# A change to a kernel

A Trainium2 kernel in raw Bass. Each change is traced through the code before it is run; then its result is given, and at the end why.

## The inputs

From the reference program:

~~~python
kernel_name = 'mk_prb_d2_jaxref_r8_e8c3ec'
~~~

The reference program's inputs, by name, type and shape:

~~~text
L0_attn_x: float32 [8, 512, 128]
L0_attn_W_qkv: float32 [384, 128]
L0_attn_W_o: float32 [128, 128]
L0_attn_log_gamma: float32 [16]
L0_ffn_Wqkv: float32 [6, 128, 3072]
L0_ffn_q_scale: float32 [6, 64]
L0_ffn_k_scale: float32 [6, 64]
L0_ffn_Wo: float32 [6, 1024, 128]
L0_ffn_ln_g: float32 [6, 128]
L0_ffn_ln_b: float32 [6, 128]
L0_ffn_W1: float32 [6, 128, 682]
L0_ffn_b1: float32 [6, 682]
L0_ffn_W2: float32 [6, 341, 128]
L0_ffn_b2: float32 [6, 128]
L1_attn_wq_w: float32 [128, 128]
L1_attn_wq_b: float32 [128]
L1_attn_wk_w: float32 [128, 128]
L1_attn_wk_b: float32 [128]
L1_attn_wv_w: float32 [128, 128]
L1_attn_wv_b: float32 [128]
L1_attn_wo_w: float32 [128, 128]
L1_attn_wo_b: float32 [128]
L1_ffn_W_fc: float32 [512, 128]
L1_ffn_ln_w: float32 [512]
L1_ffn_ln_b: float32 [512]
L1_ffn_W_proj: float32 [128, 512]
~~~

## The kernel

This version passes the check below. Parts that the changes do not touch are left out, as marked.

~~~python
import concourse.bass as bass
from concourse import mybir
from contextlib import ExitStack
import numpy as np
FP32 = mybir.dt.float32
BF16 = mybir.dt.bfloat16
F32R = mybir.dt.float32r
ALU = mybir.AluOpType
ACT = mybir.ActivationFunctionType
AX = mybir.AxisListType
D = 128
SEQS = 8
L = 512
TOK = SEQS * L
CH = 512
TILE = 128
TPS = L // TILE
HEADS = 16
DK = D // HEADS
SLOT = 32
SPLIT = 3
MROW = SPLIT * DK
QUADS = HEADS * SLOT // 128
LN_EPS = 1e-5
FIRST = 1
DEPTH = 6
DH = 64
INNER = HEADS * DH
PAIRS = HEADS // 2
WIN = 32
WPT = TILE // WIN
HID = 341
HT = 3
HW = [128, 128, HID - 256]
MLP = 512
MT = MLP // 128
def stand_alone(engine, passed):
    engine.sem_inc(passed, 1)
def layernorm_stage(nc, ps, sem, tag, src, dst, ones, eps, src2=None):
    with ExitStack() as c:
        sq = c.enter_context(nc.sbuf_tensor(f"sq_{tag}", [128, TOK], FP32))
# ... lines 42 to 49 left out
        with nc.Block() as block:
# ... lines 51 to 62 left out
            def _(dve):
                if src2 is not None:
                    with dve.Fori(0, SEQS) as i:
                        nc.vector.tensor_tensor(src(i), src(i), src2(i), ALU.add).then_inc(summed, 1)
                with dve.Fori(0, SEQS) as i:
                    dve.wait_ge(mean_done, i + 1)
                    nc.vector.tensor_tensor(dst(i), src(i), ps[:, bass.ds(i * CH, CH)],
                                            ALU.subtract).then_inc(centered, 1)
# ... lines 71 to 77 left out
            @block.scalar
            def _(act):
                with act.Fori(0, SEQS) as i:
                    act.wait_ge(centered, i + 1)
                    nc.scalar.activation(sq[:, bass.ds(i * CH, CH)], dst(i), ACT.Square).then_inc(squared, 1)
                with act.Fori(0, SEQS) as i:
                    act.wait_ge(var_done, i + 1)
                    nc.scalar.activation(sd[:, bass.ds(i * CH, CH)], ps[:, bass.ds(i * CH, CH)], ACT.Sqrt,
                                         bias=eps[:, 0:1]).then_inc(std_done, 1)
def retention_stage(nc, ps, sem, w, xn, xr, eps):
# ... lines 88 to 218 stand in the diff
                def link(ins):
# ... lines 220 to 299 stand in the diff
            return c.enter_context(nc.sbuf_tensor(f"sm_{name}", shape, dt))
        LEAD = 8
        STEPS = QUADS * TPS
        TOTAL = SEQS * STEPS
        RING = 3
        ROWS = SPLIT * DK
        ST_ORDER = (2, 3, 0, 1)
        ITEMS = {-21: ("rows", 0), -19: ("rows", 1), -17: ("rows", 2), -15: ("rows", 3), -7: ("values", 0),
                 -4: ("maxima", 0), 0: ("maxima", 1), 4: ("maxima", 2), 8: ("maxima", 3),
                 6: ("across", 0), 10: ("across", 1), 14: ("across", 2), 18: ("across", 3),
                 21: ("back", 0), 23: ("out", 0)}
        items, count = {}, {}
        for u in range(-21, TOTAL + 24):
            for rel, (what, k) in ITEMS.items():
                b, rest = divmod(u - rel, STEPS)
# ... lines 315 to 319 left out
        wv = sb("wv", [128, 128])
        bv = sb("bv", [128, 128])
        wo = sb("wo", [128, 128])
# ... lines 323 to 331 left out
        vp = sb("vp", [128, 2, TPS, HEADS, SLOT])
        pt = sb("pt", [128, RING, 4, L])
        yt = sb("yt", [128, 2, L])
# ... lines 335 to 337 left out
        loaded = sem("sm_loaded")
# ... lines 339 to 341 left out
        item_done = sem("sm_item_done")
# ... lines 343 to 348 left out
        scores_done = sem("sm_scores_done")
# ... lines 350 to 355 left out
        v_ready = sem("sm_v_ready")
        y_read = sem("sm_y_read")
# ... lines 358 to 360 left out
        out_read = sem("sm_out_read")
        unit = pt[0:4, :, :, :].rearrange("p a r l -> p (a r l)")[:, 0:2 * QUADS * L]
        PM = [ps[:, j * CH:(j + 1) * CH] for j in range(RING)]
        PS = [ps[:, (RING + j) * CH:(RING + j + 1) * CH] for j in range(RING)]
        PY = ps[:, 6 * CH:7 * CH]
        PI = ps[:, 7 * CH:8 * CH]
        ROWS_AT = slice(MROW, 128, SLOT)
        order = [items[u] for u in sorted(items)]
        def emptied(engine, n):
            what, b, k = order[n]
# ... lines 371 to 382 left out
        def place(u):
            b, k = divmod(u, STEPS)
            return b, k // TPS, k % TPS
        with nc.Block() as block:
            @block.sync
            def _(sp):
# ... lines 389 to 395 left out
                def rows(b, t):
                    if b:
                        sp.wait_ge(rows_loaded[t], 12 * 16 * b)
                    for half, places in ((hi, ((0, 1), (0, 2))[t]), (lo, ((2,), (1,))[t])):
                        sp.wait_ge((lo_ready if half is lo else hi_ready), 2 * b + t + 1)
                        if b >= 2 and half is hi:
                            sp.wait_ge(keyed_done, 4 * STEPS * (b - 1))
                        for r in range(4):
                            for cc in places:
                                at = r * SLOT + cc * DK
                                sp.dma_start((qs, ks)[t][at:at + DK, b % 2, :, :].bitcast(FP32),
                                             half[r * 32:(r + 1) * 32, t, :].bitcast(FP32)
                                             ).then_inc(rows_loaded[t], 16)
# ... lines 409 to 481 left out
                def score(m, r):
                    b, g, i = place(m)
                    n = 4 * m + r
                    if g == i == r == 0:
                        for t in range(2):
                            pe.wait_ge(rows_loaded[t], 12 * 16 * (b + 1))
                    if n >= RING:
                        pe.wait_ge(max_done, n + 1 - RING)
                    at = slice(r * SLOT, r * SLOT + ROWS)
                    nc.tensor.matmul(PM[n % RING], qs[at, b % 2, g, i * TILE:(i + 1) * TILE], ks[at, b % 2, g, :],
                                     start=True, stop=True).then_inc(scores_done, 1)
# ... lines 493 to 502 left out
                def weigh(u):
                    b, g, j = place(u)
                    pe.wait_ge(exp_done, 4 * (u + 1))
                    if j == 0:
                        pe.wait_ge(y_read, b * QUADS + g)
                        if g == 0:
                            pe.wait_ge(v_ready, b + 1)
                    for r in range(4):
                        last = nc.tensor.matmul(PY[r * SLOT:(r + 1) * SLOT, :], vp[:, b % 2, j, 4 * g + r, :],
                                                pt[:, u % RING, r, :], start=(j == 0), stop=(j == TPS - 1))
                    last.then_inc(pv_done, 1)
# ... lines 514 to 636 left out
        def sb(name, shape, dt=FP32):
            return c.enter_context(nc.sbuf_tensor(f"tr_{name}", shape, dt))
# ... lines 639 to 644 left out
        wo = sb("wo", [128, PAIRS, 128])
# ... lines 646 to 649 left out
        lng = sb("lng", [128, 1])
        lnb = sb("lnb", [128, 1])
        qks = sb("qks", [128, 2, DH])
        base = sb("base", [128, 4, TPS, DH])
# ... lines 654 to 656 left out
        pick = sb("pick", [32, 2, CH], F32R)
# ... lines 658 to 667 left out
        qt = sb("qt", [128, PAIRS, TILE])
        kt = sb("kt", [128, PAIRS, WIN + L])
# ... lines 670 to 674 left out
        rr = sb("rr", [128, 2, PAIRS])
# ... lines 676 to 692 left out
        whi_ready = [sem(f"tr_whi_ready_{i}") for i in "qkv"]
        wlo_ready = [sem(f"tr_wlo_ready_{i}") for i in "qkv"]
# ... lines 695 to 736 left out
        x_ready = sem("tr_x_ready")
        PS = [ps[:, 0:CH], ps[:, CH:2 * CH]]
# ... lines 739 to 752 left out
        turns, use = [], {}
# ... lines 754 to 802 left out
        def bank(turn):
            return PT[use[turn] % 2]
# ... lines 805 to 1056 left out
                def output(h):
                    emptied(pe, ("wo", h))
                    pe.wait_ge(ot_ready, 4 * h + 4)
                    if h % (2 * SEQS) == 0:
                        pe.wait_ge(wo_loaded, 16 * (h // (2 * SEQS) + 1))
                    for a in range(PAIRS):
                        last = nc.tensor.matmul(bank(("wo", h))[:, 0:2 * TILE], wo[:, a, :], ot[:, a, :],
                                                start=(a == 0), stop=(a == PAIRS - 1))
                    last.then_inc(turn_done, 1)
# ... lines 1066 to 1162 left out
                def sum_squares(n, i):
                    if i == 0 and n >= 2:
                        dve.wait_ge(newton, 4 * (n - 1))
                    dve.wait_ge(sq_done, 4 * n + 2 * i + 2)
                    nc.vector.tensor_reduce(ss[:, n % 2, i, :],
                                            sqr[:, 2 * i:2 * i + 2, :].rearrange("p a (h d) -> p (a h) d", d=DH),
                                            AX.X, ALU.add).then_inc(ss_done, 1)
# ... lines 1170 to 1192 left out
                def residual(h):
                    dve.wait_ge(turn_done, use[("wo", h)] + 1)
                    cols = slice(h % (2 * SEQS) * 2 * TILE, (h % (2 * SEQS) + 1) * 2 * TILE)
                    nc.vector.tensor_tensor(xa[:, cols], xa[:, cols], bank(("wo", h))[:, 0:2 * TILE],
                                            ALU.add).then_inc(xb_ready, 1)
# ... lines 1198 to 1259 left out
                def square(n, i):
                    act.wait_ge(qk_done, 4 * n + i + 1)
                    if i % 2 == 0 and n:
                        act.wait_ge(ss_done, 2 * n - 1 + i // 2)
                    nc.scalar.activation(sqr[:, i, :], PK[i % 2], ACT.Square).then_inc(sq_done, 1)
# ... lines 1265 to 1396 left out
def mlp_stage(nc, ps, sem, w, xn, xr, xcat, ones4, eps):
    with ExitStack() as c:
        def sb(name, shape, dt=FP32):
            return c.enter_context(nc.sbuf_tensor(f"ml_{name}", shape, dt))
# ... lines 1401 to 1410 left out
        loaded = sem("ml_loaded")
# ... lines 1412 to 1414 left out
        w_ready = sem("ml_w_ready")
# ... lines 1416 to 1425 left out
        out_done = sem("ml_out_done")
        out_read = sem("ml_out_read")
        stored = sem("ml_stored")
        act_passed = sem("ml_act_passed")
        def bank(k):
            return ps[:, k * CH:(k + 1) * CH]
        from_first = (centered, gelu_done, out_read, std_done)
        with nc.Block() as block:
# ... lines 1434 to 1477 left out
            def _(dve):
                steps = [0]
                def link(ins):
                    steps[0] += 1
                    ins.then_inc(prep, 1)
                    dve.wait_ge(prep, steps[0])
# ... lines 1484 to 1513 left out
            def _(act):
# ... lines 1515 to 1518 left out
                with act.Fori(0, SEQS // 2) as i2:
                    for par in range(2):
# ... lines 1521 to 1527 left out
                        for j in range(MT):
# ... lines 1529 to 1531 left out
                            nc.scalar.activation(h, h, ACT.Identity, bias=lnb[:, j:j + 1]).then_inc(affine_done, 1)
def program(nc, w, out):
    ctx = ExitStack()
    with ctx:
        def sem(name):
            return ctx.enter_context(nc.semaphore(name))
        def sb(name, shape, dt=FP32):
            return ctx.enter_context(nc.sbuf_tensor(name, shape, dt))
# ... lines 1540 to 1542 left out
        eps = sb("eps", [128, 1])
        ident = sb("ident", [128, 128])
        ps = ctx.enter_context(nc.psum_tensor("ps", [128, 8 * CH], FP32))
# ... lines 1546 to 1551 left out
        with ExitStack() as part:
            xr = part.enter_context(nc.sbuf_tensor("xr", [128, TOK], FP32))
            with nc.Block() as block:
                @block.sync
                def _(sp):
                    sp.dma_start(xr[:, :], w["x"]).then_inc(x_loaded, 16)
# ... lines 1558 to 1564 left out
            layernorm_stage(nc, ps, sem, "a", plain(xr), plain(xa), ones, eps)
            retention_stage(nc, ps, sem, w, plain(xa), plain(xr), eps)
            with nc.Block() as block:
                @block.sync
                def _(sp):
                    sp.dma_start(kept, xr[:, :]).then_inc(x_kept, 16)
                    sp.wait_ge(x_kept, 16)
        transformer_stage(nc, ps, sem, w, xa, ones, eps, ident)
        with ExitStack() as part:
            xr = part.enter_context(nc.sbuf_tensor("xr2", [128, TOK], FP32))
            with nc.Block() as block:
                @block.sync
                def _(sp):
                    sp.dma_start(xr[:, :], kept).then_inc(x_back, 16)
                    sp.wait_ge(x_back, 16)
            layernorm_stage(nc, ps, sem, "b", plain(xr), plain(xa), ones, eps, src2=plain(xa))
            softmax_stage(nc, ps, sem, w, plain(xa), plain(xr), ident)
            mlp_stage(nc, ps, sem, w, plain(xa), plain(xr), out, ones4, eps)
# ... lines 1583 to 1590 stand in the diff
    i, j = (np.arange(128) % WIN)[:, None], np.arange(2 * WIN)[None, :]
    seen = (j >= i) & (j <= i + WIN)
    first = seen & ((j >= WIN) | (np.arange(128) >= WIN)[:, None])
    m = np.stack([np.where(first, 0.0, -1e30), np.where(seen, 0.0, -1e30)], 1)
    t["c_mask"] = np.ascontiguousarray(np.tile(m, (1, 1, PAIRS))).astype(bf)
    p = np.zeros((32, 2, PAIRS, 2 * WIN), f)
    for e in range(2):
        for hp in range(PAIRS):
            p[e * PAIRS + hp, e, hp] = 1.0
# ... lines 1600 to 1608 left out
    sc = np.concatenate([sc, sc], -1).astype(f)
    sgn = np.where(np.arange(DH) < DH // 2, -1, 1).astype(f)
    tb = np.stack([np.cos(fr) * sc * f(8.0), np.sin(fr) * sc * sgn * f(8.0), np.cos(fr) / sc, np.sin(fr) / sc * sgn])
    t["c_xpos"] = np.ascontiguousarray(tb.reshape(4, TPS, 128, DH).transpose(2, 0, 1, 3).astype(f))
    hh = DK // 2
    inv = (f(1.0) / f(10000.0) ** (np.arange(hh, dtype=f) / f(hh))).astype(f)
    ang = pos[:, None] * inv[None, :]
    rt = np.zeros((DK, 4, L), f)
    for k, s in ((0, f(DK ** -0.5)), (2, f(1.0))):
# ... lines 1618 to 1645 stand in the diff
    w["tr_wqkv"] = np.concatenate([qkv[:, :, 0:2], qkv[:, :, 2:3, place]], 2).reshape(DEPTH * D, 3 * INNER)
    wo = f["L0_ffn_Wo"].reshape(DEPTH, HEADS, DH, D)[:, place]
    w["tr_wo"] = np.ascontiguousarray(wo.reshape(DEPTH, PAIRS, 128, D).transpose(0, 2, 1, 3)
                                      ).reshape(DEPTH * 128, PAIRS * D)
    w["tr_w1"] = f["L0_ffn_W1"].reshape(DEPTH * D, 2 * HID)
    w2 = np.zeros((DEPTH, HT * 128, D), np.float32)
    w2[:, :HID] = f["L0_ffn_W2"]
    w["tr_w2"] = np.ascontiguousarray(w2.reshape(DEPTH, HT, 128, D).transpose(0, 2, 1, 3)).reshape(DEPTH * 128, HT * D)
    b1 = np.zeros((DEPTH, 2, HT * 128), np.float32)
# ... lines 1655 to 1691 left out
~~~

## The check

Each version is built for the chip and then run in the instruction-level simulator with its race detector on. The run must end, and the outputs must be finite and agree with the reference within bounds. A version can fail by a data race, a semaphore race, a deadlock, NaN or inf, wrong values, a read of memory that it has not written, or a refusal by the build. The simulator fills memory that was never written with NaN and refuses most reads of bytes that still belong to an earlier tile. The race detector takes semaphore waits and drains, with what follows from them, as order. Queue order serves between TensorE's matmuls and transposes, except in the row-tile case below; on another engine it does not order a compute instruction's write after an earlier compute instruction's read, whatever the distance. It also counts as data races, when nothing orders them, two engines on one PSUM bank and 32-partition quadrant, reads included; two matmuls from different row tiles of one tiling mode into one bank and quadrant; and two Pool instructions in which different Q7 cores both read or both write the same 16 partitions, the cores being counted from each operand's start partition. A wait on an engine's compute instruction covers its earlier compute instructions. Most reads of SBUF or PSUM bytes last written under another tensor's name are refused, padding included.

## Change 1, to the kernel above

~~~diff
--- before.py
+++ after.py
@@ -88,131 +88,254 @@
     with ExitStack() as c:
         def sb(name, shape, dt=FP32):
             return c.enter_context(nc.sbuf_tensor(f"ret_{name}", shape, dt))
-        wq = sb("wq", [128, 512])
-        wk = sb("wk", [128, 512])
-        wkc = sb("wkc", [128, 128])
-        wv = sb("wv", [128, 512])
-        wo = sb("wo", [128, QUADS, 128])
+        HALF = 64
+        CHUNKS = L // HALF
+        PASSES = 4
+        TOTAL = SEQS * PASSES
+        wq = sb("wq", [128, 128])
+        wkv = sb("wkv", [128, 256])
+        wo = sb("wo", [128, 128])
         small = sb("small", [128, HEADS])
-        gam = sb("gam", [128, HEADS])
-        lag = sb("lag", [128, L])
-        decay = sb("decay", [128, HEADS, L])
-        xcur = sb("xcur", [128, L])
-        qt = sb("qt", [128, QUADS, L], F32R)
-        kt = sb("kt", [128, QUADS, L], F32R)
-        rest = sb("rest", [128, 2 * QUADS, L])
-        split = sb("split", [128, 2, 2])
-        vp = sb("vp", [128, TPS, 512])
+        gam = sb("gam", [128, HEADS + 1])
+        lng = sb("lng", [128, HEADS + 1])
+        lag = sb("lag", [128, HALF])
+        seen = sb("seen", [128, HALF])
+        ahead = sb("ahead", [128, HALF])
+        left = sb("left", [128, 1])
+        pick = sb("pick", [128, 4])
+        blocks = sb("blocks", [128, 128])
+        decay = sb("decay", [128, 4, 4, HALF])
+        qdec = sb("qdec", [128, HALF])
+        kdec = sb("kdec", [128, HEADS])
+        over = sb("over", [128, 1])
+        q = sb("q", [128, 2, L])
+        qd = sb("qd", [128, 2, L])
+        kz = sb("kz", [128, 2, 4, L])
+        kv = sb("kv", [128, 2, TPS, 256])
         ksq = sb("ksq", [128, TPS, 128])
         krs = sb("krs", [128, TPS, HEADS])
-        at = sb("at", [128, 2, TPS, L])
-        yt = sb("yt", [128, QUADS, L])
+        kg = sb("kg", [128, TPS, HEADS])
+        kd = sb("kd", [128, TPS, 128])
+        vz = sb("vz", [128, 2, TPS, 4, 4, 4, DK])
+        at = sb("at", [128, 3, 2, CH])
+        state = sb("state", [128, CHUNKS - 1, 128])
+        held = sb("held", [128, 2, CHUNKS - 1, 128])
+        y = sb("y", [128, TPS, 2, HALF])
+        po = sb("po", [128, L])
         loaded = sem("ret_loaded")
         prep = sem("ret_prep")
-        w_ready = sem("ret_w_ready")
         neg_ready = sem("ret_neg_ready")
         exp_ready = sem("ret_exp_ready")
         gamma_ready = sem("ret_gamma_ready")
         ln_ready = sem("ret_ln_ready")
-        power_ready = sem("ret_power_ready")
-        decay_ready = sem("ret_decay_ready")
-        x_ready = sem("ret_x_ready")
-        proj_done = sem("ret_proj_done")
-        qk_read = sem("ret_qk_read")
-        qk_ready = sem("ret_qk_ready")
+        power_done = sem("ret_power_done")
+        tables_ready = sem("ret_tables_ready")
+        w_ready = sem("ret_w_ready")
+        vz_zeroed = sem("ret_vz_zeroed")
+        item_done = sem("ret_item_done")
+        kv_read = sem("ret_kv_read")
+        q_read = sem("ret_q_read")
+        k_read = sem("ret_k_read")
         ksq_done = sem("ret_ksq_done")
         ksum_done = sem("ret_ksum_done")
         kstd_done = sem("ret_kstd_done")
         krs_done = sem("ret_krs_done")
-        v_ready = sem("ret_v_ready")
+        kg_ready = sem("ret_kg_ready")
+        kd_ready = sem("ret_kd_ready")
+        vz_ready = sem("ret_vz_ready")
+        qd_ready = sem("ret_qd_ready")
         scores_done = sem("ret_scores_done")
-        weights_done = sem("ret_weights_done")
-        y_done = sem("ret_y_done")
+        at_ready = sem("ret_at_ready")
+        weighed = sem("ret_weighed")
+        crossed = sem("ret_crossed")
+        state_done = sem("ret_state_done")
+        held_ready = sem("ret_held_ready")
         y_read = sem("ret_y_read")
-        out_done = sem("ret_out_done")
         out_read = sem("ret_out_read")
-        PQ = [ps[:, 0:CH], ps[:, CH:2 * CH]]
-        PS = [ps[:, (2 + j) * CH:(3 + j) * CH] for j in range(TPS)]
-        PY = ps[:, 6 * CH:7 * CH]
-        PO = ps[:, 7 * CH:8 * CH]
-        NQK = 2 * QUADS
-        UNITS = NQK + 2 * TPS
-        from_first = (ksq_done, out_read, v_ready, weights_done, y_read)
+        added = sem("ret_added")
+        PS = [ps[:, j * CH:(j + 1) * CH] for j in range(4)]
+        PY = [ps[:, (4 + f) * CH:(5 + f) * CH] for f in range(2)]
+        PG = [ps[:, (6 + g) * CH:(7 + g) * CH] for g in range(2)]
+        LOADS = 16 * 11
+        order, use = [], {}
+        for u in range(-PASSES, TOTAL + 2):
+            b, p = divmod(u, PASSES)
+            if p == 0 and b + 1 < SEQS:
+                order += [("kv", b + 1, 0), ("kv", b + 1, 1)]
+            if p == 1 and b + 1 < SEQS:
+                order.append(("q", b + 1, 0))
+            if p == 1 and b >= 1:
+                order.append(("out", b - 1, 0))
+            if p == 2 and b + 1 < SEQS:
+                order.append(("k", b + 1, 0))
+            if p == 3 and b + 1 < SEQS:
+                order += [("state", b + 1, 0), ("state", b + 1, 1)]
+        for n, item in enumerate(order):
+            use[item] = n
+        def bank(*item):
+            return PG[use[item] % 2]
+        def emptied(pe, *item):
+            n = use[item] - 2
+            if n < 0:
+                return
+            what, b, k = order[n]
+            if what == "kv":
+                pe.wait_ge(kv_read, 2 * b + k + 1)
+            elif what == "q":
+                pe.wait_ge(q_read, b + 1)
+            elif what == "k":
+                pe.wait_ge(k_read, b + 1)
+            elif what == "state":
+                pe.wait_ge(state_done, (CHUNKS - 1) * (b + 1) - k)
+            else:
+                pe.wait_ge(out_read, b + 1)
+        def place(u):
+            b, p = divmod(u, PASSES)
+            return b, p // 2, p % 2
         with nc.Block() as block:
             @block.sync
             def _(sp):
-                for counter in from_first:
-                    sp.sem_inc(counter, FIRST)
-                sp.dma_start(wq[:, :], w["ret_wq"]).then_inc(loaded, 16)
-                sp.dma_start(wkc[:, :], w["ret_wk"]).then_inc(loaded, 16)
-                sp.dma_start(wv[:, :], w["ret_wv"]).then_inc(loaded, 16)
-                sp.dma_start(wo[:, :, :], w["ret_wo"]).then_inc(loaded, 16)
-                sp.dma_start(gam[:, :], w["log_gamma"].partition_broadcast(128)).then_inc(loaded, 16)
-                sp.dma_start(lag[:, :], w["c_lag"]).then_inc(loaded, 16)
-                sp.dma_start(split[:, :, :], w["c_split"]).then_inc(loaded, 16)
+                for dst, name in ((gam[:, HEADS:HEADS + 1], "ret_lgp"), (lag[:, :], "c_lag"), (left[:, :], "c_left"),
+                                  (ahead[:, :], "c_ahead"), (wq[:, :], "ret_wq"), (wkv[:, :], "ret_wkv"),
+                                  (seen[:, :], "c_seen"), (pick[:, :], "c_quad"), (blocks[:, :], "c_blocks"),
+                                  (wo[:, :], "ret_wo")):
+                    sp.dma_start(dst, w[name]).then_inc(loaded, 16)
+                sp.dma_start(gam[:, 0:HEADS], w["log_gamma"].partition_broadcast(128)).then_inc(loaded, 16)
             @block.gpsimd
             def _(pool):
-                nc.gpsimd.tensor_copy(xcur[:, :], xn(0)).then_inc(x_ready, 1)
-                pool.wait_ge(power_ready, 1)
-                nc.gpsimd.affine_select(out=decay[:, :, :], in_=decay[:, :, :], compare_op=ALU.is_ge, fill=0.0,
-                                        base=0, pattern=[[0, HEADS], [1, L]],
-                                        channel_multiplier=-1).then_inc(decay_ready, 1)
-                with pool.Fori(1, SEQS) as b:
-                    pool.wait_ge(proj_done, b * UNITS)
-                    nc.gpsimd.tensor_copy(xcur[:, :], xn(b)).then_inc(x_ready, 1)
+                def decayed_q(b):
+                    pool.wait_ge(q_read, b + 1)
+                    if b >= 2:
+                        pool.wait_ge(crossed, b - 1)
+                    nc.gpsimd.tensor_tensor(qd[:, b % 2, :].rearrange("p (c t) -> p c t", t=HALF),
+                                            q[:, b % 2, :].rearrange("p (c t) -> p c t", t=HALF),
+                                            qdec[:, :].unsqueeze(1).broadcast_to([128, CHUNKS, HALF]),
+                                            ALU.mult).then_inc(qd_ready, 1)
+                def decayed_k(b):
+                    pool.wait_ge(kg_ready, b + 1)
+                    if b:
+                        pool.wait_ge(item_done, use[("state", b - 1, 1)] + 1)
+                    for t in range(TPS):
+                        last = nc.gpsimd.tensor_tensor(kd[:, t, :].rearrange("p (h d) -> p h d", d=DK),
+                                                       kv[:, b % 2, t, 0:128].rearrange("p (h d) -> p h d", d=DK),
+                                                       kg[:, t, :].unsqueeze(2).broadcast_to([128, HEADS, DK]),
+                                                       ALU.mult)
+                    last.then_inc(kd_ready, 1)
+                def diagonal(b):
+                    pool.wait_ge(state_done, (CHUNKS - 1) * (b + 1))
+                    if b >= 2:
+                        pool.wait_ge(crossed, b - 1)
+                    nc.gpsimd.tensor_tensor(held[:, b % 2, :, :], state[:, :, :],
+                                            blocks[:, :].unsqueeze(1).broadcast_to([128, CHUNKS - 1, 128]),
+                                            ALU.mult).then_inc(held_ready, 1)
+                def residual(b):
+                    pool.wait_ge(out_read, b + 1)
+                    nc.gpsimd.tensor_tensor(xr(b), xr(b), po[:, :], ALU.add).then_inc(added, 1)
+                pool.wait_ge(tables_ready, 1)
+                for u in range(-PASSES, TOTAL + 2):
+                    b, p = divmod(u, PASSES)
+                    if p == 1 and b + 1 < SEQS:
+                        decayed_q(b + 1)
+                    if p == 1 and 0 <= b < SEQS:
+                        diagonal(b)
+                    if p == 2 and b + 1 < SEQS:
+                        decayed_k(b + 1)
+                    if p == 2 and 0 <= b - 1 < SEQS:
+                        residual(b - 1)
+                residual(SEQS - 1)
             @block.tensor
             def _(pe):
-                def score(b, h):
-                    g, r = h // 4, SLOT * (h % 4)
-                    for j in range(TPS):
-                        pe.wait_ge(weights_done, ((b * HEADS + h) * TPS + (0 if h == 0 else j + 1 - TPS)) + FIRST)
-                        t0 = min(j * TILE, L - 2 * TILE)
-                        nc.tensor.matmul(PS[j][:, 0:L - t0], kt[r:r + SLOT, g, j * TILE:(j + 1) * TILE],
-                                         qt[r:r + SLOT, g, t0:L], start=True, stop=True).then_inc(scores_done, 1)
-                def weigh(b, h):
-                    g, r = h // 4, SLOT * (h % 4)
-                    if h % 4 == 0:
-                        pe.wait_ge(y_read, b * QUADS + g + FIRST)
-                    for j in range(TPS):
-                        pe.wait_ge(weights_done, (b * HEADS + h) * TPS + (j + 1) + FIRST)
-                        last = nc.tensor.matmul(PY[r:r + SLOT, j * TILE:L], vp[:, j, h * SLOT:(h + 1) * SLOT],
-                                                at[:, h % 2, j, 0:L - j * TILE],
-                                                start=(j == 0), stop=(j == TPS - 1))
-                    last.then_inc(y_done, 1)
-                pe.wait_ge(w_ready, SPLIT)
-                with pe.Fori(0, SEQS) as b:
-                    pe.wait_ge(x_ready, b + 1)
-                    for u in range(UNITS):
-                        if u == 0:
-                            pe.wait_ge(ksq_done, b * TPS + FIRST)
-                        elif u == 1:
-                            pe.wait_ge(v_ready, b * TPS + FIRST)
-                        elif u < NQK + 2:
-                            pe.wait_ge(qk_read, b * NQK + (u - 1))
-                        else:
-                            pe.wait_ge((ksq_done, v_ready)[u % 2], b * TPS + (u - NQK) // 2 + FIRST)
-                        if u < NQK:
-                            g = u // 2
-                            nc.tensor.matmul(PQ[u % 2], (wq, wk)[u % 2][:, g * 128:(g + 1) * 128], xcur[:, :],
-                                             start=True, stop=True).then_inc(proj_done, 1)
-                        else:
-                            t = (u - NQK) // 2
-                            rhs, n = ((wkc, 128), (wv, 512))[u % 2]
-                            nc.tensor.matmul(PQ[u % 2][:, 0:n], xcur[:, t * TILE:(t + 1) * TILE], rhs[:, :],
-                                             start=True, stop=True).then_inc(proj_done, 1)
-                    pe.wait_ge(v_ready, b * TPS + TPS + FIRST)
-                    pe.wait_ge(qk_ready, b * NQK + NQK)
-                    score(b, 0)
-                    for h in range(1, HEADS):
-                        score(b, h)
-                        weigh(b, h - 1)
-                    weigh(b, HEADS - 1)
-                    pe.wait_ge(y_read, b * QUADS + QUADS + FIRST)
-                    pe.wait_ge(out_read, b + FIRST)
-                    for g in range(QUADS):
-                        last = nc.tensor.matmul(PO, wo[:, g, :], yt[:, g, :],
-                                                start=(g == 0), stop=(g == QUADS - 1))
-                    last.then_inc(out_done, 1)
+                def score(u):
+                    b, tp, rp = place(u)
+                    pe.wait_ge(k_read, b + 1)
+                    if u >= 2:
+                        pe.wait_ge(at_ready, 2 * (u - 1))
+                    for i in range(4):
+                        for t in range(2):
+                            for f in range(2):
+                                for rr in range(2):
+                                    r = slice(32 * (2 * rp + rr), 32 * (2 * rp + rr) + 32)
+                                    t0 = (2 * tp + t) * TILE + f * HALF
+                                    last = nc.tensor.matmul(
+                                        PS[2 * rp + rr][f * HALF:(f + 1) * HALF, (4 * t + i) * HALF:(4 * t + i + 1) * HALF],
+                                        kz[r, b % 2, i, t0:t0 + HALF], q[r, b % 2, t0:t0 + HALF],
+                                        start=True, stop=True)
+                    last.then_inc(scores_done, 1)
+                def weigh(u):
+                    b, tp, rp = place(u)
+                    pe.wait_ge(at_ready, 2 * u + 2)
+                    if u % PASSES == 0:
+                        pe.wait_ge(vz_ready, b + 1)
+                        pe.wait_ge(y_read, b)
+                    for t in range(2):
+                        for i in range(4):
+                            for rr in range(2):
+                                for f in range(2):
+                                    r = slice(f * HALF, (f + 1) * HALF)
+                                    o = slice(32 * (2 * rp + rr), 32 * (2 * rp + rr) + 32)
+                                    n = 2 * tp + t
+                                    last = nc.tensor.matmul(
+                                        PY[f][o, n * HALF:(n + 1) * HALF],
+                                        vz[r, b % 2, n, i, 2 * rp + rr, :, :].rearrange("p i d -> p (i d)"),
+                                        at[r, u % 3, rr, (4 * t + i) * HALF:(4 * t + i + 1) * HALF],
+                                        start=(tp == 0 and t == 0 and i == 0), stop=True, skip_group_check=True)
+                    last.then_inc(weighed, 1)
+                def across(b):
+                    pe.wait_ge(held_ready, b + 1)
+                    pe.wait_ge(qd_ready, b + 1)
+                    for n in range(1, CHUNKS):
+                        last = nc.tensor.matmul(PY[n % 2][:, n // 2 * HALF:(n // 2 + 1) * HALF],
+                                                held[:, b % 2, n - 1, :], qd[:, b % 2, n * HALF:(n + 1) * HALF],
+                                                start=False, stop=True, skip_group_check=True)
+                    last.then_inc(crossed, 1)
+                def rows(b, k):
+                    emptied(pe, "kv", b, k)
+                    for t in range(2):
+                        t0 = (2 * k + t) * TILE
+                        last = nc.tensor.matmul(bank("kv", b, k)[:, t * 256:(t + 1) * 256], xn(b)[:, t0:t0 + TILE],
+                                                wkv[:, :], start=True, stop=True)
+                    last.then_inc(item_done, 1)
+                def columns(what, b):
+                    emptied(pe, what, b, 0)
+                    nc.tensor.matmul(bank(what, b, 0), wq[:, :] if what == "q" else wkv[:, 0:128], xn(b),
+                                     start=True, stop=True).then_inc(item_done, 1)
+                def states(b):
+                    emptied(pe, "state", b, 0)
+                    emptied(pe, "state", b, 1)
+                    pe.wait_ge(kd_ready, b + 1)
+                    for n in range(CHUNKS - 1):
+                        f, t = n % 2, n // 2
+                        r = slice(f * HALF, (f + 1) * HALF)
+                        last = nc.tensor.matmul(bank("state", b, f)[:, t * 128:(t + 1) * 128], kd[r, t, :],
+                                                kv[r, b % 2, t, 128:256], start=True, stop=True)
+                    last.then_inc(item_done, 2)
+                def output(b):
+                    emptied(pe, "out", b, 0)
+                    pe.wait_ge(y_read, b + 1)
+                    nc.tensor.matmul(bank("out", b, 0), wo[:, :], y[:, :, :, :].rearrange("p n f t -> p (n f t)"),
+                                     start=True, stop=True).then_inc(item_done, 1)
+                pe.wait_ge(loaded, LOADS)
+                pe.wait_ge(w_ready, 1)
+                for u in range(-PASSES, TOTAL + 2):
+                    b, p = divmod(u, PASSES)
+                    if 0 <= u < TOTAL:
+                        score(u)
+                    if p == 0 and b + 1 < SEQS:
+                        rows(b + 1, 0)
+                    if 0 <= u - 1 < TOTAL:
+                        weigh(u - 1)
+                    if p == 0 and 0 <= b - 1 < SEQS:
+                        across(b - 1)
+                    if p == 0 and b + 1 < SEQS:
+                        rows(b + 1, 1)
+                    if p == 1 and b + 1 < SEQS:
+                        columns("q", b + 1)
+                    if p == 1 and 0 <= b - 1 < SEQS:
+                        output(b - 1)
+                    if p == 2 and b + 1 < SEQS:
+                        columns("k", b + 1)
+                    if p == 3 and b + 1 < SEQS:
+                        states(b + 1)
             @block.vector
             def _(dve):
                 steps = [0]
@@ -220,80 +343,156 @@
                     steps[0] += 1
                     ins.then_inc(prep, 1)
                     dve.wait_ge(prep, steps[0])
-                dve.wait_ge(loaded, 112)
-                wk3 = wkc[:, :].rearrange("p (h d) -> p h d", d=DK)
+                def decayed(u):
+                    b, tp, rp = place(u)
+                    dve.wait_ge(scores_done, u + 1)
+                    if u >= 3:
+                        dve.wait_ge(weighed, u - 2)
+                    for rr in range(2):
+                        nc.vector.tensor_tensor(at[:, u % 3, rr, :].rearrange("p (t a) -> p t a", t=2),
+                                                PS[2 * rp + rr].rearrange("p (t a) -> p t a", t=2),
+                                                decay[:, 2 * rp + rr, :, :].rearrange("p i t -> p (i t)").unsqueeze(
+                                                    1).broadcast_to([128, 2, 4 * HALF]), ALU.mult).then_inc(at_ready, 1)
+                def sum_squares(b):
+                    dve.wait_ge(ksq_done, b + 1)
+                    nc.vector.tensor_reduce(krs[:, :, :], ksq[:, :, :].rearrange("p t (h d) -> p t h d", d=DK),
+                                            AX.X, ALU.add).then_inc(ksum_done, 1)
+                def inverse(b):
+                    dve.wait_ge(kstd_done, b + 1)
+                    nc.vector.reciprocal(krs[:, :, :], krs[:, :, :]).then_inc(krs_done, 1)
+                    dve.wait_ge(krs_done, b + 1)
+                    if b:
+                        dve.wait_ge(kd_ready, b)
+                    nc.vector.tensor_tensor(kg[:, :, :], krs[:, :, :],
+                                            kdec[:, :].unsqueeze(1).broadcast_to([128, TPS, HEADS]),
+                                            ALU.mult).then_inc(kg_ready, 1)
+                def values(b):
+                    if b >= 2:
+                        dve.wait_ge(weighed, PASSES * (b - 1))
+                    for t in range(TPS):
+                        for i in range(4):
+                            v = kv[:, b % 2, t, 128:256].rearrange("p (r i d) -> p r i d", r=4, d=DK)[:, :, i, :]
+                            s = krs[:, t, :].rearrange("p (r i) -> p r i", r=4)[:, :, i]
+                            last = nc.vector.tensor_tensor(vz[:, b % 2, t, i, :, i, :], v,
+                                                           s.unsqueeze(2).broadcast_to([128, 4, DK]), ALU.mult)
+                    last.then_inc(vz_ready, 1)
+                def recur(b):
+                    for n in range(CHUNKS - 1):
+                        src = bank("state", b, n % 2)[:, n // 2 * 128:(n // 2 + 1) * 128]
+                        if n == 0:
+                            dve.wait_ge(item_done, use[("state", b, 1)] + 1)
+                            if b:
+                                dve.wait_ge(held_ready, b)
+                            nc.vector.tensor_copy(state[:, 0, :], src).then_inc(state_done, 1)
+                        else:
+                            dve.wait_ge(state_done, (CHUNKS - 1) * b + n)
+                            nc.vector.scalar_tensor_tensor(state[:, n, :], state[:, n - 1, :], over[:, 0:1], src,
+                                                           ALU.mult, ALU.add).then_inc(state_done, 1)
+                dve.wait_ge(loaded, LOADS)
+                link(nc.vector.tensor_scalar(gam[:, :], gam[:, :], -1.0, 80.0, ALU.mult, ALU.min))
+                nc.vector.tensor_scalar(gam[:, :], gam[:, :], -80.0, None, ALU.max).then_inc(neg_ready, 1)
+                wk3 = wkv[:, 0:128].rearrange("p (h d) -> p h d", d=DK)
                 link(nc.vector.tensor_reduce(small[:, :], wk3, AX.X, ALU.add))
                 link(nc.vector.tensor_scalar(small[:, :], small[:, :], 1.0 / DK, None, ALU.mult))
-                link(nc.vector.memset(wk[:, :], 0.0))
-                link(nc.vector.tensor_tensor(wk3, wk3, small[:, :].unsqueeze(2).broadcast_to([128, HEADS, DK]),
-                                             ALU.subtract))
-                for i in range(SPLIT):
-                    nc.vector.tensor_copy(wk[:, :].rearrange("p (h s) -> p h s", s=SLOT)[:, :, i * DK:(i + 1) * DK],
-                                          wk3).then_inc(w_ready, 1)
-                link(nc.vector.tensor_scalar(gam[:, :], gam[:, :], -1.0, 80.0, ALU.mult, ALU.min))
-                nc.vector.tensor_scalar(gam[:, :], gam[:, :], -80.0, None, ALU.max).then_inc(neg_ready, 1)
+                nc.vector.tensor_tensor(wk3, wk3, small[:, :].unsqueeze(2).broadcast_to([128, HEADS, DK]),
+                                        ALU.subtract).then_inc(w_ready, 1)
                 dve.wait_ge(exp_ready, 1)
                 link(nc.vector.tensor_scalar(gam[:, :], gam[:, :], 1.0, None, ALU.add))
                 link(nc.vector.reciprocal(gam[:, :], gam[:, :]))
                 nc.vector.tensor_scalar(gam[:, :], gam[:, :], 2.0 ** -64, None, ALU.max).then_inc(gamma_ready, 1)
-                with dve.Fori(0, SEQS) as b:
-                    for u in range(UNITS):
-                        t = (u - NQK) // 2
-                        if u < NQK:
-                            dve.wait_ge(qk_read, b * NQK + (u + 1))
-                            o = (qt, kt)[u % 2][:, u // 2, :]
-                            nc.vector.scalar_tensor_tensor(o, o.bitcast(FP32), split[:, u % 2, 0:1], rest[:, u, :],
-                                                           ALU.mult, ALU.add).then_inc(qk_ready, 1)
-                        elif u % 2 == 0:
-                            dve.wait_ge(ksq_done, b * TPS + (t + 1) + FIRST)
-                            nc.vector.tensor_reduce(krs[:, t, :], ksq[:, t, :].rearrange("p (h d) -> p h d", d=DK),
-                                                    AX.X, ALU.add).then_inc(ksum_done, 1)
-                        else:
-                            dve.wait_ge(proj_done, b * UNITS + (u + 1))
-                            dve.wait_ge(kstd_done, b * TPS + (t + 1))
-                            nc.vector.reciprocal(krs[:, t, :], krs[:, t, :]).then_inc(krs_done, 1)
-                            dve.wait_ge(krs_done, b * TPS + (t + 1))
-                            nc.vector.tensor_tensor(vp[:, t, :].rearrange("p (h s) -> p h s", s=SLOT),
-                                                    PQ[1].rearrange("p (h s) -> p h s", s=SLOT),
-                                                    krs[:, t, :].unsqueeze(2).broadcast_to([128, HEADS, SLOT]),
-                                                    ALU.mult).then_inc(v_ready, 1)
-                    dve.wait_ge(decay_ready, 1)
-                    for h in range(HEADS):
-                        for j in range(TPS):
-                            dve.wait_ge(scores_done, (b * HEADS + h) * TPS + (j + 1))
-                            if j == 0 and h >= 2:
-                                dve.wait_ge(y_done, b * HEADS + (h - 1))
-                            n = L - j * TILE
-                            o = j * TILE - min(j * TILE, L - 2 * TILE)
-                            nc.vector.tensor_tensor(at[:, h % 2, j, 0:n], PS[j][:, o:o + n], decay[:, h, 0:n],
-                                                    ALU.mult).then_inc(weights_done, 1)
-                    dve.wait_ge(out_done, b + 1)
-                    nc.vector.tensor_tensor(xr(b), xr(b), PO, ALU.add).then_inc(out_read, 1)
+                nc.vector.memset(vz[:, :, :, :, :, :, :], 0.0).then_inc(vz_zeroed, 1)
+                dve.wait_ge(power_done, 1)
+                nc.vector.tensor_tensor(decay[:, :, :, :].rearrange("p r i t -> p (r i) t"),
+                                        decay[:, :, :, :].rearrange("p r i t -> p (r i) t"),
+                                        seen[:, :].unsqueeze(1).broadcast_to([128, HEADS, HALF]),
+                                        ALU.mult).then_inc(tables_ready, 1)
+                dve.wait_ge(tables_ready, 1)
+                dve.wait_ge(vz_zeroed, 1)
+                for u in range(-PASSES, TOTAL + 2):
+                    b, p = divmod(u, PASSES)
+                    if p == 2 and b + 1 < SEQS:
+                        inverse(b + 1)
+                    if 0 <= u < TOTAL:
+                        decayed(u)
+                    if p == 0 and 0 <= b < SEQS:
+                        recur(b)
+                    if p == 1 and b + 1 < SEQS:
+                        sum_squares(b + 1)
+                    if p == 2 and b + 1 < SEQS:
+                        values(b + 1)
             @block.scalar
             def _(act):
+                def copy_rows(b, k):
+                    act.wait_ge(item_done, use[("kv", b, k)] + 1)
+                    if b >= 2 and k == 0:
+                        act.wait_ge(vz_ready, b - 1)
+                        act.wait_ge(item_done, use[("state", b - 2, 1)] + 1)
+                    nc.scalar.activation(kv[:, b % 2, 2 * k:2 * k + 2, :].rearrange("p t a -> p (t a)"),
+                                         bank("kv", b, k), ACT.Copy).then_inc(kv_read, 1)
+                def square(b):
+                    act.wait_ge(kv_read, 2 * b + 2)
+                    if b:
+                        act.wait_ge(ksum_done, b)
+                    nc.scalar.activation(ksq[:, :, :], kv[:, b % 2, :, 0:128], ACT.Square).then_inc(ksq_done, 1)
+                def deviation(b):
+                    act.wait_ge(ksum_done, b + 1)
+                    nc.scalar.activation(krs[:, :, :], krs[:, :, :], ACT.Sqrt, scale=1.0 / DK,
+                                         bias=eps[:, 0:1]).then_inc(kstd_done, 1)
+                def copy_q(b):
+                    act.wait_ge(item_done, use[("q", b, 0)] + 1)
+                    if b >= 2:
+                        act.wait_ge(scores_done, PASSES * (b - 1))
+                        act.wait_ge(qd_ready, b - 1)
+                    nc.scalar.activation(q[:, b % 2, :], bank("q", b, 0), ACT.Copy).then_inc(q_read, 1)
+                def copy_k(b):
+                    act.wait_ge(item_done, use[("k", b, 0)] + 1)
+                    if b >= 2:
+                        act.wait_ge(scores_done, PASSES * (b - 1))
+                    for i in range(4):
+                        last = nc.scalar.activation(kz[:, b % 2, i, :], bank("k", b, 0), ACT.Copy,
+                                                    scale=pick[:, i:i + 1])
+                    last.then_inc(k_read, 1)
+                def copy_y(b):
+                    act.wait_ge(crossed, b + 1)
+                    if b:
+                        act.wait_ge(item_done, use[("out", b - 1, 0)] + 1)
+                    both = ps[:, 4 * CH:6 * CH].rearrange("p (f a) -> p f a", f=2)[:, :, 0:TPS * HALF]
+                    for f in range(2):
+                        last = nc.scalar.activation(y[:, :, f, :],
+                                                    both[:, f, :].rearrange("p (n t) -> p n t", t=HALF), ACT.Copy)
+                    last.then_inc(y_read, 1)
+                def copy_out(b):
+                    act.wait_ge(item_done, use[("out", b, 0)] + 1)
+                    if b:
+                        act.wait_ge(added, b)
+                    nc.scalar.activation(po[:, :], bank("out", b, 0), ACT.Copy).then_inc(out_read, 1)
                 act.wait_ge(neg_ready, 1)
                 nc.scalar.activation(gam[:, :], gam[:, :], ACT.Exp).then_inc(exp_ready, 1)
                 act.wait_ge(gamma_ready, 1)
-                nc.scalar.activation(small[:, :], gam[:, :], ACT.Ln).then_inc(ln_ready, 1)
+                nc.scalar.activation(lng[:, :], gam[:, :], ACT.Ln).then_inc(ln_ready, 1)
                 act.wait_ge(ln_ready, 1)
                 for h in range(HEADS):
-                    last = nc.scalar.activation(decay[:, h, :], lag[:, :], ACT.Exp, scale=small[:, h:h + 1])
-                last.then_inc(power_ready, 1)
-                with act.Fori(0, SEQS) as b:
-                    for u in range(NQK):
-                        act.wait_ge(proj_done, b * UNITS + (u + 1))
-                        nc.scalar.activation((qt, kt)[u % 2][:, u // 2, :], PQ[u % 2], ACT.Copy)
-                        nc.scalar.activation(rest[:, u, :], PQ[u % 2], ACT.Copy,
-                                             scale=split[:, u % 2, 1:2]).then_inc(qk_read, 1)
-                    for t in range(TPS):
-                        act.wait_ge(proj_done, b * UNITS + (NQK + 2 * t + 1))
-                        nc.scalar.activation(ksq[:, t, :], PQ[0][:, 0:128], ACT.Square).then_inc(ksq_done, 1)
-                        act.wait_ge(ksum_done, b * TPS + (t + 1))
-                        nc.scalar.activation(krs[:, t, :], krs[:, t, :], ACT.Sqrt, scale=1.0 / DK,
-                                             bias=eps[:, 0:1]).then_inc(kstd_done, 1)
-                    for g in range(QUADS):
-                        act.wait_ge(y_done, b * HEADS + 4 * (g + 1))
-                        nc.scalar.activation(yt[:, g, :], PY, ACT.Copy).then_inc(y_read, 1)
+                    nc.scalar.activation(decay[:, h // 4, h % 4, :], lag[:, :], ACT.Exp, scale=lng[:, h:h + 1])
+                nc.scalar.activation(qdec[:, :], ahead[:, :], ACT.Exp, scale=lng[:, HEADS:HEADS + 1])
+                nc.scalar.activation(over[:, :], ahead[:, HALF - 1:HALF], ACT.Exp, scale=lng[:, HEADS:HEADS + 1])
+                nc.scalar.activation(kdec[:, :], lng[:, 0:HEADS], ACT.Exp, scale=left[:, 0:1]).then_inc(power_done, 1)
+                for u in range(-PASSES, TOTAL + 2):
+                    b, p = divmod(u, PASSES)
+                    if p == 0 and b + 1 < SEQS:
+                        copy_rows(b + 1, 0)
+                    if p == 0 and 0 <= b - 1 < SEQS:
+                        copy_y(b - 1)
+                    if p == 0 and b + 1 < SEQS:
+                        copy_rows(b + 1, 1)
+                        square(b + 1)
+                    if p == 1 and b + 1 < SEQS:
+                        copy_q(b + 1)
+                    if p == 1 and 0 <= b - 1 < SEQS:
+                        copy_out(b - 1)
+                    if p == 1 and b + 1 < SEQS:
+                        deviation(b + 1)
+                    if p == 2 and b + 1 < SEQS:
+                        copy_k(b + 1)
 def softmax_stage(nc, ps, sem, w, xn, xr, ident):
     with ExitStack() as c:
         def sb(name, shape, dt=FP32):
@@ -1583,8 +1782,14 @@
 def constants():
     f = np.float32
     t = {}
-    c = np.arange(L)[None, :] - np.arange(128)[:, None]
+    c = np.arange(64)[None, :] - (np.arange(128) % 64)[:, None]
     t["c_lag"] = np.maximum(c, 0).astype(f)
+    t["c_seen"] = (c >= 0).astype(f)
+    t["c_ahead"] = np.tile(np.arange(1, 65, dtype=f), (128, 1))
+    t["c_left"] = (63 - np.arange(128) % 64).astype(f).reshape(128, 1)
+    h = np.arange(128) // DK
+    t["c_quad"] = (h[:, None] % 4 == np.arange(4)[None, :]).astype(f)
+    t["c_blocks"] = (h[:, None] == h[None, :]).astype(f)
     t["c_ident"] = np.eye(128, dtype=f)
     bf = mybir.dt.np(BF16)
     t["c_identb"] = np.eye(128).astype(bf)
@@ -1618,28 +1823,19 @@
         rt[:hh, k], rt[hh:, k] = np.cos(ang).T * s, np.cos(ang).T * s
         rt[:hh, k + 1], rt[hh:, k + 1] = -np.sin(ang).T * s, np.sin(ang).T * s
     t["c_rope"] = np.ascontiguousarray(rt[dense_rows() % DK])
-    sp = np.tile(np.array([1, 0], f), (SLOT, 2, 1))
-    sp[DK:2 * DK, 0] = sp[2 * DK:3 * DK, 1] = (-1, 1)
-    t["c_split"] = np.tile(sp, (4, 1, 1))
     return t
 def dense_rows():
     r, d, g = np.meshgrid(np.arange(4), np.arange(DK), np.arange(QUADS), indexing="ij")
     return (DK * (4 * g + r) + d).reshape(-1)
-def slots(m, times=1):
-    p = np.zeros((m.shape[0], HEADS, SLOT), m.dtype)
-    p[:, :, :times * DK] = np.tile(m.reshape(m.shape[0], HEADS, DK), (1, 1, times))
-    return p.reshape(m.shape[0], HEADS * SLOT)
-def slot_rows(m):
-    return np.ascontiguousarray(slots(np.ascontiguousarray(m.T)).T.reshape(QUADS, 128, -1).transpose(1, 0, 2))
 def layout(inp):
     f = {k: np.asarray(v) for k, v in inp.items()}
     w = constants()
     w["x"] = np.ascontiguousarray(f["L0_attn_x"].reshape(TOK, D).T)
     qkv = f["L0_attn_W_qkv"]
-    w["ret_wq"] = slots(qkv[0:D].T, SPLIT)
-    w["ret_wk"] = np.ascontiguousarray(qkv[D:2 * D].T)
-    w["ret_wv"] = slots(qkv[2 * D:3 * D].T)
-    w["ret_wo"] = slot_rows(f["L0_attn_W_o"].T)
+    w["ret_wq"] = np.ascontiguousarray(qkv[0:D].T)
+    w["ret_wkv"] = np.ascontiguousarray(qkv[D:3 * D].T)
+    w["ret_wo"] = np.ascontiguousarray(f["L0_attn_W_o"].T)
+    w["ret_lgp"] = np.repeat(f["L0_attn_log_gamma"].reshape(HEADS), DK).reshape(128, 1)
     w["log_gamma"] = f["L0_attn_log_gamma"]
     place = [4 * i + 2 * k + e for k in range(2) for e in range(2) for i in range(4)]
     qkv = f["L0_ffn_Wqkv"].reshape(DEPTH, D, 3, HEADS, DH)
~~~

### Trace

1. Hunks in order.
- Hunk 1: retention tiles become `q`, `qd`, `kz`, `kv`, `vz`, `at`, `state`, `held`, `y`, `po`. Banks are PS 0-3, PY 4-5, PG 6-7. There are 31 semaphores where 24 stood. SP, Pool and PE code is new, with static loops over u = -4..33.
- Hunk 2: the DVE and ACT code is new.
- Hunk 3: `c_lag` shrinks to 64 columns; `c_seen`, `c_ahead`, `c_left`, `c_quad` and `c_blocks` appear.
- Hunk 4: `c_split`, `slots` and `slot_rows` go; `ret_wkv` and `ret_lgp` arrive. Whether left-out lines still use the removed names is not printed.

2. Loads. Ten pairs in the tuple plus `log_gamma` make 11, and `LOADS = 16 * 11`. DVE and PE wait for it. ACT follows through `neg_ready`, Pool through `tables_ready`. Each new table (`pick`, `blocks`, `left`) is thus loaded before its first reader.

3. Setup chain. `link` orders the first clamp of `gam`. The second gives `neg_ready`, ACT's Exp gives `exp_ready`, DVE's last max gives `gamma_ready`, and Ln gives `ln_ready`. `power_done` sits on the last ACT table write, which covers the 16 decay writes. DVE masks with `seen` after `power_done`. The memset of `vz` is closed by `vz_zeroed`. All 17 columns of `gam` are loaded.

4. PG ring. Uses run kv(0)=0,1; q(0)=2; k(0)=3; state(0)=4,5; kv(1)=6,7; q(1)=8; k(1)=9; state(1)=10,11; kv(2)=12,13; q(2)=14; out(0)=15; k(2)=16; state(2)=17,18. PE emits the same order. `item_done` rises by one per item and by 2 for the state pair, so every `use+1` matches. kv(1,0), use 6, follows state(0,0): the wait is 7*1-0=7, and bank 0's last reader is n=6, increment 7. kv(1,1) waits 6, and n=5 is increment 6. At the end out(6) waits `state_done` 56 and out(7) waits 55; `recur(7)` gives both.

5. Row tiles in `score`. K=32 rows at 32r write `PS[r]`, so row tile and bank are tied. The two f halves are column tiles of one row tile. Reuse at u waits `at_ready` 2(u-1), which is both reads of u-2. No bank conflict.

6. Row tiles in `weigh` and `states`. Rows f*64 go to `PY[f]`, or to the state bank of f. Within one call, two row tiles never share a bank. `across` uses all 128 rows, a different mode, and stands after `weigh(4b+3)` on the queue.

7. Do the start flags lose sums? The Trainium skill's page PSUM — Partial Sum Buffer says a starting matmul clears the bank's bits on the quadrants it writes, not the data. In pass 0, t=0, i=0 starts quadrants 0,1; pass 1 starts 2,3. Column n=0 with i=1..3 adds; n=1 with i=0 finds clear bits and overwrites, then adds. Passes 2 and 3 (tp=1) do so for n=2,3. `across` adds onto set bits for chunks 1..7, and chunk 0 correctly gets nothing. In `rows` and `score`, later starts clear bits of finished one-shot results only. The sums hold.

8. PY reuse. `copy_y(b)` waits `crossed` b+1; `weigh(4(b+1))` waits `y_read` b+1. ACT and PE are never there together.

9. `krs` looks thin. `sum_squares(b)` overwrites it while the reads of `values(b-1)` are on the same DVE queue. Is there a wait between? `recur(b-1)` stands between and contains `dve.wait_ge(state_done, (CHUNKS - 1) * b + n)` in its own numbering, a wait on a DVE instruction later than `values(b-1)`. For b=1: `values(0)` at u=-2, `recur(0)` at u=0 waits its own first write, `sum_squares(1)` at u=1. That wait covers the earlier reads.

10. `kv` slot b%2. `copy_rows(b,0)` waits `vz_ready` b-1 and state(b-2). `values(b-2)` follows `kstd`, `ksum` and `ksq_done`, so `square(b-2)` on ACT's own queue is finished too; Pool's read ended before the state matmuls. `copy_rows(b,1)` stands behind them.

11. Other slots.
- `q`, `kz`: `scores_done` 4(b-1) covers every pass of b-2, and `qd_ready` b-1 covers Pool.
- `qd`, `held`: `crossed` b-1 covers `across(b-2)`.
- `at[u % 3]`: `weighed` u-2 covers `weigh(u-3)`.
- `vz`: `weighed` 4(b-1).
- `kd`: `item_done` of state(b-1).
- `kg`: `kd_ready` b.
- `state`: `held_ready` b.
- `y`: out(b-1). `po`: `added` b.
For `q` and `kz`, `score` waits only `k_read`, but `copy_q` is earlier on ACT, so it is covered.

12. Deadlock, middle trip b=3 (u=12..15). PE u=12: score(12) needs decayed(10); rows(4,0) needs recur(3), which follows decayed(12) and needs `held_ready` 3 from diagonal(2) at u=9. weigh(11); across(2) needs diagonal(2). rows(4,1) follows. ACT copies rows, y(2), rows, then squares. u=13: q(4), then weigh(12) before both needs y_read 3; out(2); ACT copy_out(2) needs added 2 from residual(1) at Pool u=10. DVE sum_squares(4), then ACT deviation(4). u=14: inverse(4), Pool decayed_k(4). u=15: states(4). No cycle. Prologue: states(0) needs kd_ready 1 from decayed_k(0), which follows inverse(0), at u=-2. Epilogue: across(7) at u=32, out(7) at u=33, and the final `residual(SEQS - 1)` waits `out_read` 8.

13. Mathematics. Query t in chunk n and key s in chunk n-1 have lag 64+t-s = (t+1)+(63-s), which is `ahead` plus `left`; `over` is gamma^64. `held` as lhsT sums over key dimensions, and `blocks` keeps equal heads. `pick` splits heads 4r+i, matching `decay[:, h // 4, h % 4, :]` and `vz[..., i, :, i, :]`. Within a chunk `krs` scales v; across chunks it scales k through `kg`. Each applies once. Token order in `y` is n, f, t, as output needs. The gamma floor 2^-64 keeps Ln finite, and Exp merely underflows to 0.

14. Operands. Pool touches SBUF only, all operands from partition 0, so no Q7 cores cross. `scalar_tensor_tensor` has one PSUM input. All PSUM writers are matmuls in fp32, each within one bank. Space: `kz` 16, `vz` 16, `at` 12, `kv` 8, `held` 7 KiB and the rest come near 90 KiB, plus 32 for `xr` and `xa`, far below the limit.

15. Remaining doubts: the 7-dim access pattern of the `vz` memset is one contiguous run, while the Trainium skill's page SBUF — State Buffer gives operands a 4-D layout, so it rests on merging of contiguous dimensions. `then_inc(item_done, 2)` is a compute increment above 1. Neither is shown to fail by the printed lines. The semaphore total grows by 7; its sum cannot be formed.

16. Weighing: no race, cycle or wrong sum was found. The riskiest access is `sum_squares` rewriting `krs` after the reads in `values`, closed by the self-wait on `state_done` in `recur`. The forecast is that the version passes, with a build refusal as the main residual risk.

Verdict before the run: it passes the check (chance of passing: 80 in 100).

### Result

The version passed the check.

## Why change 1 passed

A near version failed with a data race:

~~~text
PsumBankConflict: PSUM bank conflict (core 0): PE WRITE(ps) and the earlier DVE READ(ps) both use PSUM bank 6, partitions 0-31, and nothing orders them: the earlier instruction is DVE instruction #65 and engine PE is only synchronized with DVE instructions through #64.
[cut]
~~~

From that version to this one:

~~~diff
--- before.py
+++ after.py
@@ -187,5 +187,5 @@
                 pe.wait_ge(k_read, b + 1)
             elif what == "state":
-                pe.wait_ge(state_done, (CHUNKS - 1) * (b + 1) - (1 - k))
+                pe.wait_ge(state_done, (CHUNKS - 1) * (b + 1) - k)
             else:
                 pe.wait_ge(out_read, b + 1)
~~~

The easiest place to break is the hand-back of the two `PG` banks from DVE to PE. `recur` reads the states through `bank("state", b, n % 2)` for n = 0 to 6, so `("state", b, 0)` is last read at n = 6, increment 7(b+1), and `("state", b, 1)` at n = 5, increment 7(b+1)-1. The line `pe.wait_ge(state_done, (CHUNKS - 1) * (b + 1) - k)` asks exactly for these.

The near version has `- (1 - k)`. For k = 0 it waits for one increment too few, and the n = 6 read is unordered. The first such reuse is `rows(1, 0)`: item 6 follows item 4, `("state", 0, 0)`, in `PG[0]`, bank 6; it waits for 6 where 7 is needed. That fits the message: bank 6, PE write, earlier DVE read #65, PE synchronized only through #64. The message does not print the two instructions, so this pair is likely.

The deciding rule, from the check and the message, is that PE and DVE on one bank and quadrant need an order, reads included. The Trainium skill's page PSUM — Partial Sum Buffer says the chip raises an error for such an overlap. The counts come from the code. The passing version's behaviour on a chip is not run.

The trace in hindsight. The forecast was right. Step 4 decided it: it recounts the item order, gives 7 for `("state", 0, 0)` with n = 6 as last reader and 6 for `("state", 0, 1)` with n = 5, the very counts that the near version swaps. Step 16 names the `krs` rewrite as riskiest; its closing wait in `recur` does stand between the two. The result settles step 15's doubts for build and simulator: the `vz` memset, `then_inc(item_done, 2)` and the semaphore total were accepted. Step 1 left open whether left-out lines use the removed helpers; the pass shows that none that ran needed them.

To carry over. When a change lets several item kinds share rotating PSUM banks, find for each bank the last read by loop index and compare its increment with the wait before reuse, especially where an odd number of reads alternates over two banks.
